# A change to a kernel

A Trainium2 kernel in Tile for eight cores. Each change is traced through the code before it is run; then its result is given, and at the end why.

## The inputs

From the reference program:

~~~python
kernel_name = 'mk_adaln_d1_jaxref_r8_efa4a6'
~~~

The reference program's inputs, by name, type and shape, before any split over the cores:

~~~text
L0_attn_x: bfloat16 [2, 1024, 256]
L0_attn_g_norm: bfloat16 [256]
L0_attn_Wq: bfloat16 [256, 2048]
L0_attn_Wkv: bfloat16 [256, 256]
L0_attn_Wout: bfloat16 [2048, 256]
L0_attn_g_out: bfloat16 [256]
L0_ffn_router_w: bfloat16 [8, 256]
L0_ffn_w1: bfloat16 [8, 352, 256]
L0_ffn_w2: bfloat16 [8, 256, 176]
L0_c: bfloat16 [2, 256]
L0_wmod: bfloat16 [256, 1536]
~~~

## The kernel

This version passes the check below.

~~~python
import concourse.tile as tile
import concourse.bass as bass
from concourse import mybir
from concourse.masks import make_identity
BF = mybir.dt.bfloat16
F16 = mybir.dt.float16
F32 = mybir.dt.float32
U32 = mybir.dt.uint32
AF = mybir.ActivationFunctionType
OP = mybir.AluOpType
AX = mybir.AxisListType
ET = mybir.EngineType
_ALL = ("core_a", "core_b", "hbm")
GROUPS = [list(range(8))]
def input_shard_spec():
    return {
        "L0_attn_x": (None, _ALL, None),
        "L0_ffn_w1": (_ALL, None, None),
        "L0_ffn_w2": (_ALL, None, None),
    }
def kernel(tc, ins, outs):
    nc = tc.nc
    from contextlib import ExitStack
    with ExitStack() as ctx:
        sb = ctx.enter_context(tc.sbuf_pool(name="sb", bufs=1))
        wk = ctx.enter_context(tc.sbuf_pool(name="wk", bufs=2))
        dram = ctx.enter_context(tc.tile_pool(name="dram", bufs=1, space=bass.MemoryType.DRAM))
        psS = ctx.enter_context(tc.psum_pool(name="psS", bufs=3))
        psO = ctx.enter_context(tc.psum_pool(name="psO", bufs=2))
        psM = ctx.enter_context(tc.psum_pool(name="psM", bufs=3))
        modd = dram.tile([4, 2, 256], F32, name="modd")
        every = [sb.tile([128, 8, 258], F16, name=f"every{b}") for b in range(2)]
        W1 = sb.tile([128, 4, 1408], BF, name="W1")
        W2d = dram.tile([8, 2, 88, 256], BF, name="W2d")
        fall = [sb.tile([128, 8, 258], BF, name="fall0")]
        fpart = [sb.tile([32, 8, 256], BF, name=f"fpart{i}") for i in range(4)]
        fslow = [sb.tile([128, 8, 256], BF, name=f"fslow{b}") for b in range(2)]
        cc = ctx.enter_context(tc.collective(
            replica_groups=GROUPS, sems=11,
            shared_outs=[every[0][:], every[1][:], W1[:], W2d[:], fall[0][:], *(t[:] for t in fpart), fslow[0][:], fslow[1][:]]))
        _body(tc, nc, ins, outs[0], sb, wk, psS, psO, psM, every, W1, W2d, modd, fall, fpart, fslow, cc)
def _body(tc, nc, ins, out, sb, wk, psS, psO, psM, every, W1, W2d, modd, fall, fpart, fslow, cc):
    from contextlib import ExitStack
    order = ExitStack()
    order.enter_context(tc.manual_schedule(engines={ET.PE, ET.Activation, ET.DVE, ET.Pool, ET.SP}))
    x_d, wmod_d, c_d = ins["L0_attn_x"], ins["L0_wmod"], ins["L0_c"]
    V, S, G, PE = nc.vector, nc.scalar, nc.gpsimd, nc.tensor
    def pm(shape, dt=F32, name="pm"):
        return psM.tile(shape, dt, tag="pm", name=name)
    def pS(shape, dt=F32, name="s"):
        return psS.tile(shape, dt, tag="s", name=name)
    def pO(shape, dt=F32, name="o"):
        return psO.tile(shape, dt, tag="o", name=name)
    x = sb.tile([128, 2, 256], BF, name="x")
    nc.sync.dma_start(out=x[:], in_=x_d.rearrange("b p c -> p b c"))
    cT = sb.tile([128, 2, 2], BF, name="cT")
    nc.scalar.dma_start(out=cT[:], in_=c_d.rearrange("b (k p) -> p b k", p=128))
    wm0 = sb.tile([128, 2, 512], BF, name="wm0")
    wmr = wmod_d.rearrange("(k p) n -> p k n", p=128)
    for cols in (slice(256, 512), slice(0, 256)):
        nc.sync.dma_start(out=wm0[:, :, cols], in_=wmr[:, :, cols])
    gn = sb.tile([128, 2], BF, name="gn")
    nc.sync.dma_start(out=gn[:], in_=ins["L0_attn_g_norm"].rearrange("(k p) -> p k", p=128))
    wkv = sb.tile([128, 2, 256], BF, name="wkv")
    nc.sync.dma_start(out=wkv[:], in_=ins["L0_attn_Wkv"].rearrange("(k p) n -> p k n", p=128))
    wq = sb.tile([128, 2, 2048], BF, name="wq")
    wqr = ins["L0_attn_Wq"].rearrange("(k p) n -> p k n", p=128)
    for i in range(2):
        nc.sync.dma_start(out=wq[:, :, 1024 * i:1024 * i + 1024], in_=wqr[:, :, 1024 * i:1024 * i + 1024])
    w1o = sb.tile([88, 4, 256], BF, name="w1o")
    nc.sync.dma_start(out=w1o[:], in_=ins["L0_ffn_w1"][0].rearrange("(t p) c -> p t c", p=88))
    w2o = sb.tile([128, 2, 176], BF, name="w2o")
    nc.sync.dma_start(out=w2o[:], in_=ins["L0_ffn_w2"][0].rearrange("(t p) c -> p t c", p=128))
    rw8 = sb.tile([8, 256], BF, name="rw8")
    nc.sync.dma_start(out=rw8[:], in_=ins["L0_ffn_router_w"][:, :])
    go = sb.tile([128, 2], BF, name="go")
    nc.sync.dma_start(out=go[:], in_=ins["L0_attn_g_out"].rearrange("(k p) -> p k", p=128))
    dz = sb.tile([128, 512], BF, name="dz")
    V.memset(dz[:], 0.0)
    mhalf = sb.tile([128, 4], F32, name="mhalf")
    V.memset(mhalf[:], -0.5)
    send = [sb.tile([128, 258], F16, name=f"send{b}") for b in range(2)]
    for b in range(2):
        V.memset(send[b][:, 256:258], 1.0)
    warm = sb.tile([128, 1], F32, name="warm")
    S.activation(out=warm[:], in_=dz[:, 0:1], func=AF.Tanh)
    idb = sb.tile([128, 128], BF, name="idb")
    make_identity(nc, idb[:])
    idh = sb.tile([128, 128], F16, name="idh")
    V.tensor_copy(idh[:], idb[:])
    iota8 = sb.tile([128, 8], F32, name="iota8")
    G.iota(iota8[:], [[1, 8]], base=0, channel_multiplier=0, allow_small_or_imprecise_dtypes=True)
    ones = sb.tile([128, 1], BF, name="ones")
    V.memset(ones[:], 1.0)
    dps = pS([128, 512], name="dummy")
    def dummies(n, w=512):
        for _ in range(n):
            PE.matmul(dps[:, 0:w], dz[:, 0:128], dz[:, 0:w], start=True, stop=True)
    dummies(6)
    def stats(src, name):
        st = sb.tile([128, 6], F32, name="st_" + name)
        V.bn_stats(st[:], src)
        mv = sb.tile([128, 2], F32, name="mv_" + name)
        V.bn_aggr(mv[:], st[:])
        return mv
    def rsq(out_ap, src, eps):
        n = src.shape[-1]
        e = wk.tile([128, n], F32, name="rsq_e", bufs=6)
        V.tensor_scalar(e[:], src, eps, None, OP.add)
        G.tensor_tensor(out_ap, e[:], mhalf[:, 0:n], OP.pow)
    r1 = [sb.tile([128, 1], F32, name=f"r1_{b}") for b in range(2)]
    xc = [sb.tile([128, 256], F32, name=f"xc{b}") for b in range(2)]
    st0 = sb.tile([128, 6], F32, name="st_h1_0")
    V.bn_stats(st0[:], x[:, 0, :])
    th = sb.tile([128, 2, 2], F32, name="th")
    S.activation(out=th[:], in_=cT[:], func=AF.Tanh, scale=0.5)
    chc = sb.tile([128, 2, 2], F32, name="chc")
    V.tensor_scalar(chc[:], cT[:], 0.5, None, OP.mult)
    mv0 = sb.tile([128, 2], F32, name="mv_h1_0")
    V.bn_aggr(mv0[:], st0[:])
    sc = sb.tile([128, 2, 2], F16, name="sc")
    V.scalar_tensor_tensor(sc[:], th[:], 1.0, chc[:], OP.add, OP.mult)
    rsq(r1[0][:], mv0[:, 1:2], 1e-5)
    V.tensor_scalar(xc[0][:], x[:, 0, :], mv0[:, 0:1], None, OP.subtract)
    def mod_mm(dst, b, w, col):
        for k in range(2):
            PE.matmul(dst, sc[:, b, k:k + 1].to_broadcast([128, 128]), w[:, k, col:col + dst.shape[-1]],
                      start=(k == 0), stop=(k == 1))
    CA = [None, None]
    SA = [None, None]
    for b in range(2):
        al = pO if b == 0 else pS
        CA[b] = al([128, 256], name=f"ca{b}")
        mod_mm(CA[b][:], b, wm0, 256)
        SA[b] = al([128, 256], name=f"sa{b}")
        mod_mm(SA[b][:], b, wm0, 0)
    dummies(6, 256)
    xnT = [[sb.tile([128, 128], F16, name=f"xnT{b}{k}") for k in range(2)] for b in range(2)]
    epsk = [sb.tile([128, 1], F32, name=f"epsk{b}") for b in range(2)]
    epsq = [sb.tile([128, 1], F32, name=f"epsq{b}") for b in range(2)]
    r2 = [sb.tile([128, 1], F32, name=f"r2_{b}") for b in range(2)]
    z = [sb.tile([128, 256], F32, name=f"z{b}") for b in range(2)]
    hh = [sb.tile([128, 256], F32, name=f"h{b}") for b in range(2)]
    hs = [sb.tile([128, 1], F32, name=f"hs{b}") for b in range(2)]
    xn = [sb.tile([128, 256], F16, name=f"xn{b}") for b in range(2)]
    def z_op(b):
        V.scalar_tensor_tensor(z[b][:], CA[b][:], 1.0, xc[b][:], OP.add, OP.mult)
    def h_op(b):
        V.scalar_tensor_tensor(hh[b][:], z[b][:], r1[b][:], SA[b][:], OP.mult, OP.add, accum_out=hs[b][:])
    def hs_op(b):
        V.tensor_scalar(hs[b][:], hs[b][:], 1.0 / 256, None, OP.mult)
    def xn_op(b):
        V.tensor_scalar(xn[b][:], hh[b][:], hs[b][:], None, OP.subtract)
    gnf = sb.tile([128, 2], F32, name="gnf")
    def xnT_op(b):
        tp = [pm([128, 128], F16, name=f"xnT_ps{k}") for k in range(2)]
        for k in range(2):
            PE.transpose(tp[k][:], xn[b][:, k * 128:(k + 1) * 128], idh[:])
        S.activation(out=xnT[b][0][:], in_=tp[0][:], func=AF.Copy, scale=gnf[:, 0:1])
        V.tensor_scalar(xnT[b][1][:], tp[1][:], gnf[:, 1:2], None, OP.mult)
    def h_stats(b):
        h_stats2(b, stats(hh[b][:], f"h2_{b}"))
    def h_stats2(b, mv):
        rsq(r2[b][:], mv[:, 1:2], 1e-5)
        V.tensor_scalar(epsk[b][:], mv[:, 1:2], 1e-5, 6.25e-14, OP.add, OP.mult)
        V.tensor_scalar(epsq[b][:], mv[:, 1:2], 1e-5, 2.0 ** -12 * 1e-12, OP.add, OP.mult)
    KV = [None, None]
    RK = [sb.tile([128, 1], F32, name=f"rk{b}") for b in range(2)]
    ssk = [sb.tile([128, 1], F32, name=f"ssk{b}") for b in range(2)]
    kn = [sb.tile([128, 128], F16, name=f"kn{b}") for b in range(2)]
    def kv_mm(b):
        KV[b] = pm([128, 256], name="kv_ps")
        for k in range(2):
            PE.matmul(KV[b][:], xnT[b][k][:], wkv[:, k, :], start=(k == 0), stop=(k == 1))
        sqk = sb.tile([128, 128], F32, name=f"sqk{b}")
        S.activation(out=sqk[:], in_=KV[b][:, 0:128], func=AF.Square, scale=0.25, accum_out=ssk[b][:])
    def v_op(b):
        V.tensor_scalar(send[b][:, 128:256], KV[b][:, 128:256], r2[b][:], None, OP.mult)
    ok = sb.tile([128, 48], F32, name="ok")
    def k_check(b):
        V.scalar_tensor_tensor(send[b][:, 257:258], ssk[b][:], RK[b][:], RK[b][:], OP.mult, OP.mult)
    def q_check(b, j, ss, r):
        c = ok[:, 16 * b + 4 * j:16 * b + 4 * j + 4]
        G.tensor_tensor(c, ss, r, OP.mult)
        G.tensor_tensor(c, c, r, OP.mult)
    def kn_op(b):
        V.tensor_scalar(kn[b][:], KV[b][:, 0:128], RK[b][:], None, OP.mult)
    def kT_op(b):
        kt = pm([128, 128], F16, name="kT_ps")
        PE.transpose(kt[:], kn[b][:], idh[:])
        V.tensor_copy(send[b][:, 0:128], kt[:])
    def head_send(b):
        cc.remote_dma_broadcast_einops(every[b][:], send[b][:], remote_sem=cc.sems[b], repeat="R p f -> S p R f")
        cc.wait_inc(cc.sems[b], 16, acquire=[every[b][:]])
    qT = [[sb.tile([128, 4, 128], F16, name=f"qT{b}{j}") for j in range(4)] for b in range(2)]
    def q_mm(b, j, alloc):
        qp = alloc([128, 4, 128], name="q_ps")
        for k in range(2):
            PE.matmul(qp[:], xnT[b][k][:], wq[:, k, j * 512:(j + 1) * 512], start=(k == 0), stop=(k == 1))
        return qp
    def q_rest(b, j, qp):
        sq = wk.tile([128, 4, 128], F32, name="sq")
        S.activation(out=sq[:], in_=qp[:], func=AF.Square, scale=0.25)
        yield
        yield
        ss = wk.tile([128, 4], F32, name="ss", bufs=4)
        V.tensor_reduce(ss[:], sq[:], axis=AX.X, op=OP.add)
        yield
        r = wk.tile([128, 4], F32, name="rq", bufs=4)
        rsq(r[:], ss[:], epsq[b][:])
        yield
        yield
        yield
        yield
        qn = wk.tile([128, 4, 128], F16, name="qn", bufs=3)
        V.tensor_tensor(qn[:], qp[:], r[:].unsqueeze(2).to_broadcast([128, 4, 128]), OP.mult)
        yield
        yield
        tp = pm([128, 4, 128], F16, name="qT_ps")
        for h in range(4):
            PE.transpose(tp[:, h, :], qn[:, h, :], idh[:])
        yield
        V.tensor_copy(qT[b][j][:], tp[:])
        q_check(b, j, ss[:], r[:])
        yield
    def q_chunk(b, j):
        qp = q_mm(b, j, pm)
        yield
        yield from q_rest(b, j, qp)
    def run(g, n=99):
        for _ in range(n):
            if next(g, 0) == 0:
                return
    st1 = sb.tile([128, 6], F32, name="st_h1_1")
    V.bn_stats(st1[:], x[:, 1, :])
    z_op(0)
    mv1 = sb.tile([128, 2], F32, name="mv_h1_1")
    V.bn_aggr(mv1[:], st1[:])
    h_op(0)
    rsq(r1[1][:], mv1[:, 1:2], 1e-5)
    V.tensor_copy(gnf[:], gn[:])
    hs_op(0)
    V.tensor_scalar(xc[1][:], x[:, 1, :], mv1[:, 0:1], None, OP.subtract)
    xn_op(0)
    sth = sb.tile([128, 6], F32, name="st_h2_0")
    V.bn_stats(sth[:], hh[0][:])
    xnT_op(0)
    mvh = sb.tile([128, 2], F32, name="mv_h2_0")
    V.bn_aggr(mvh[:], sth[:])
    z_op(1)
    h_stats2(0, mvh)
    kv_mm(0)
    q0 = q_mm(0, 0, pO)
    ss = sb.tile([128, 4], F32, name="ss0")
    sq = sb.tile([128, 4, 128], F32, name="sq0")
    rq = sb.tile([128, 4], F32, name="rq0")
    qn = sb.tile([128, 4, 128], F16, name="qn0")
    for h in range(4):
        S.activation(out=sq[:, h, :], in_=q0[:, h, :], func=AF.Square, scale=0.25, accum_out=ss[:, h:h + 1])
    rsq(RK[0][:], ssk[0][:], epsk[0][:])
    v_op(0)
    rsq(rq[:, 0:2], ss[:, 0:2], epsq[0][:])
    kn_op(0)
    k_check(0)
    rsq(rq[:, 2:4], ss[:, 2:4], epsq[0][:])
    kT_op(0)
    head_send(0)
    q1 = q_mm(0, 1, pO)
    wm1 = sb.tile([128, 2, 1024], BF, name="wm1")
    V.memset(wm1[0:1, 0, 0:1], 0.0)
    nc.sync.dma_start(out=wm1[:], in_=wmr[:, :, 512:1536])
    w1t = sb.tile([128, 2, 352], BF, name="w1t")
    w2t = sb.tile([88, 2, 256], BF, name="w2t")
    W2 = sb.tile([128, 11, 256], BF, name="W2")
    rwT = sb.tile([128, 2, 8], BF, name="rwT")
    p1 = pm([128, 2, 352], BF, name="w1_ps")
    for k in range(2):
        for t in range(4):
            PE.transpose(p1[:, k, t * 88:(t + 1) * 88], w1o[:, t, k * 128:(k + 1) * 128], idb[0:88, 0:88])
    def q0_norm(i):
        V.tensor_tensor(qn[:, 2 * i:2 * i + 2, :], q0[:, 2 * i:2 * i + 2, :],
                        rq[:, 2 * i:2 * i + 2].unsqueeze(2).to_broadcast([128, 2, 128]), OP.mult)
        qt0 = pm([128, 2, 128], F16, name="qT_ps")
        for h in range(2):
            PE.transpose(qt0[:, h, :], qn[:, 2 * i + h, :], idh[:])
        return qt0
    q1r = q_rest(0, 1, q1)
    run(q1r, 1)
    qt0 = q0_norm(0)
    S.activation(out=w1t[:], in_=p1[:], func=AF.Copy)
    p2 = pm([88, 2, 256], BF, name="w2_ps")
    for t in range(2):
        for hh_ in range(2):
            PE.transpose(p2[:, t, hh_ * 128:(hh_ + 1) * 128], w2o[:, hh_, t * 88:(t + 1) * 88], idb[:])
    V.tensor_copy(qT[0][0][:, 0:2, :], qt0[:])
    S.activation(out=w2t[:], in_=p2[:], func=AF.Copy)
    rt = pm([128, 2, 8], BF, name="rw_ps")
    for k in range(2):
        PE.transpose(rt[:, k, :], rw8[:, k * 128:(k + 1) * 128], idb[0:8, 0:8])
    S.activation(out=rwT[:], in_=rt[:], func=AF.Copy)
    qt0 = q0_norm(1)
    q_check(0, 0, ss[:], rq[:])
    V.tensor_copy(qT[0][0][:, 2:4, :], qt0[:])
    h_op(1)
    run(q1r, 2)
    hs_op(1)
    run(q1r, 4)
    xn_op(1)
    def head_b():
        xnT_op(1)
        yield
        yield
        h_stats(1)
        yield
        yield
        kv_mm(1)
        yield
        yield
        rsq(RK[1][:], ssk[1][:], epsk[1][:])
        yield
        yield
        v_op(1)
        k_check(1)
        yield
        kn_op(1)
        yield
        yield
        yield
        kt = pm([128, 128], F16, name="kT_ps")
        PE.transpose(kt[:], kn[1][:], idh[:])
        yield
        yield
        V.tensor_copy(send[1][:, 0:128], kt[:])
        head_send(1)
        V.tensor_copy(wo[0:1, 0, 0:1], send[1][0:1, 0:1])
        nc.sync.dma_start(out=wo[:], in_=ins["L0_attn_Wout"].rearrange("(k p) n -> p k n", p=128))
        yield
    wo = sb.tile([128, 16, 256], BF, name="wo")
    esel = sb.tile([128, 1408], F16, name="esel")
    wpad = [sb.tile([128, 128], F16, name=f"wpad{b}") for b in range(2)]
    def esel_prep():
        for b in range(2):
            G.memset(wpad[b][:], 0.0)
        G.memset(esel[:], 1.0)
        for _ in range(8):
            yield
        G.affine_select(out=esel[:], in_=esel[:], pattern=[[1, 1408]], compare_op=OP.is_ge, fill=0.0, base=0, channel_multiplier=-176)
        for _ in range(8):
            yield
        G.affine_select(out=esel[:], in_=esel[:], pattern=[[-1, 1408]], compare_op=OP.is_ge, fill=0.0, base=175, channel_multiplier=176)
        yield
    W2g = sb.tile([128, 11, 256], F16, name="W2g")
    def w2_scale():
        for m in range(11):
            G.tensor_tensor(W2g[:, m, :], W2[:, m, :], GB[:, 1, :], OP.mult)
            yield
    MR = sb.tile([128, 4, 2, 256], F32, name="MR")
    G1, GB, SB, CB = (MR[:, v, :, :] for v in range(4))
    def mod_late():
        col = pm([128, 4, 2, 2], name="col")
        mms = [(v, k, kc) for v in range(4) for k in range(2) for kc in range(2)]
        for v, k, kc in mms:
            c0 = (0, 768, 256, 512)[v] + 128 * k
            PE.matmul(col[:, v, :, k], wm1[:, kc, c0:c0 + 128], sc[:, :, kc],
                      start=((v, k, kc) == mms[0]), stop=((v, k, kc) == mms[-1]), skip_group_check=True)
            if k == 1 and kc == 1 and v in (0, 1, 2):
                yield
        yield
        yield
        f = sb.tile([128, 4, 2, 2], F32, name="fs_f")
        u = sb.tile([128, 2, 2, 2], F32, name="fs_u")
        V.tensor_scalar(u[:], col[:, 0:2], -0.25, 0.25, OP.max, OP.min)
        s = sb.tile([128, 2, 2, 2], F32, name="fs_s")
        V.tensor_scalar(s[:], col[:, 0:2], 0.0, 0.5, OP.is_ge, OP.mult)
        V.tensor_tensor(u[:], col[:, 0:2], u[:], OP.subtract)
        V.tensor_copy(f[:, 2, :, :], col[:, 2, :, :])
        V.tensor_scalar(f[:, 3, :, :], col[:, 3, :, :], 1.0, None, OP.add)
        yield
        V.scalar_tensor_tensor(f[:, 0:2], s[:], -0.25, u[:], OP.add, OP.add)
        yield
        V.tensor_tensor(f[:, 0, :, :], f[:, 0, :, :], go[:].unsqueeze(1).to_broadcast([128, 2, 2]), OP.mult)
        yield
        hi = sb.tile([128, 16], F16, name="fs_hi")
        V.tensor_copy(hi[:], f[:].rearrange("p v b k -> p (v b k)"))
        yield
        lo = sb.tile([128, 16], F16, name="fs_lo")
        V.tensor_tensor(lo[:], f[:].rearrange("p v b k -> p (v b k)"), hi[:], OP.subtract)
        yield
        yield
        m = pm([16, 128], name="m1")
        PE.matmul(m[:], hi[:], idh[:], start=True, stop=False)
        PE.matmul(m[:], lo[:], idh[:], start=False, stop=True)
        yield
        rows = sb.tile([16, 128], F32, name="rows")
        V.tensor_copy(rows[:], m[:])
        nc.sync.dma_start(out=modd[:].rearrange("v b (k c) -> (v b k) c", k=2), in_=rows[:])
        nc.sync.dma_start(out=MR[:], in_=modd[:].unsqueeze(0).to_broadcast([128, 4, 2, 256]))
        yield
    def expert_send():
        cc.remote_dma_broadcast_einops(
            W1[:].rearrange("p a (r i) -> p a r i", r=8), w1t[:].rearrange("p k (a i) -> p (k a) i", a=2),
            remote_sem=cc.sems[2], repeat="R p a i -> S p a R i")
        yield
        cc.remote_dma_broadcast_einops(
            W2d[:], w2t[:], remote_sem=cc.sems[3], repeat="R p t h -> S R t p h")
        cc.wait_inc(cc.sems[2], 16, acquire=[W1[:]])
        yield
    def w2_load():
        cc.wait_inc(cc.sems[3], 16, acquire=[W2d[:]])
        nc.sync.dma_start(out=W2[:], in_=W2d[:].rearrange("r t p h -> (r t p) h").rearrange("(m q) h -> q m h", q=128))
        yield
    OT = [sb.tile([128, 16, 128], F16, name=f"OT{b}") for b in range(2)]
    Y = [None, None]
    def outproj(b, heads):
        for h in heads:
            PE.matmul(Y[b][:], OT[b][:, h, :], wo[:, h, :], start=(h == 0), stop=(h == 15))
    def group_norm(g, o, on):
        i = 2 * (g % 2)
        rl = wk.tile([128, 2, 1], F32, name="rl")
        V.reciprocal(rl[:], o[:, :, 128:129])
        V.tensor_tensor(on[:, i:i + 2, :], o[:, :, 0:128], rl[:].to_broadcast([128, 2, 128]), OP.mult)
    def group_post(b, g, o, on):
        yield
        group_norm(g, o, on)
        yield
        if g % 2 == 0 and not (b == 1 and g == 6):
            return
        hs_ = range(4) if g != 7 or b == 0 else range(2, 4)
        if b == 1 and g == 6:
            hs_ = range(2)
        yield
        if not (b == 1 and g >= 6):
            yield
        tp = pm([128, len(hs_), 128], F16, name="oT_ps")
        for a, h in enumerate(hs_):
            PE.transpose(tp[:, a, :], on[:, h, :], idh[:])
        yield
        h0 = 4 * (g // 2) + hs_[0]
        V.tensor_copy(OT[b][:, h0:h0 + len(hs_), :], tp[:])
        yield
    X1 = sb.tile([128, 2, 256], F32, name="X1")
    hT = [sb.tile([128, 2, 128], F16, name=f"hT{b}") for b in range(2)]
    wT = [sb.tile([128, 128], F16, name=f"wT{b}") for b in range(2)]
    def post_ln(b):
        y = Y[b]
        mv = stats(y[:], f"o1_{b}")
        r = sb.tile([128, 1], F32, name=f"ro1_{b}")
        rsq(r[:], mv[:, 1:2], 1e-5)
        t = wk.tile([128, 256], F32, name="t_o")
        V.scalar_tensor_tensor(t[:], y[:], mv[:, 0:1], G1[:, b, :], OP.subtract, OP.mult)
        yield
        yield
        V.scalar_tensor_tensor(X1[:, b, :], t[:], r[:], x[:, b, :], OP.mult, OP.add)
        mv2 = stats(X1[:, b, :], f"o2_{b}")
        rr = sb.tile([128, 1], F32, name=f"ro2_{b}")
        rsq(rr[:], mv2[:, 1:2], 1e-5)
        t2 = wk.tile([128, 256], F32, name="t_o2")
        V.scalar_tensor_tensor(t2[:], X1[:, b, :], mv2[:, 0:1], CB[:, b, :], OP.subtract, OP.mult)
        yield
        yield
        h = wk.tile([128, 256], F16, name="h_o")
        V.scalar_tensor_tensor(h[:], t2[:], rr[:], SB[:, b, :], OP.mult, OP.add)
        yield
        yield
        yield
        tp = [pm([128, 128], F16, name=f"hT_ps{k}") for k in range(2)]
        for k in range(2):
            PE.transpose(tp[k][:], h[:, k * 128:(k + 1) * 128], idh[:])
        S.activation(out=hT[b][:, 0, :], in_=tp[0][:], func=AF.Copy)
        V.tensor_copy(hT[b][:, 1, :], tp[1][:])
        yield
        yield
    def router(b, scale=0.25):
        lp = pm([128, 8], name="lg_ps")
        for k in range(2):
            PE.matmul(lp[:], hT[b][:, k, :], rwT[:, k, :], start=(k == 0), stop=(k == 1))
        yield
        m8 = wk.tile([128, 8], F32, name="m8")
        i8 = wk.tile([128, 8], U32, name="i8")
        V.max_with_indices(m8[:], i8[:], lp[:])
        d = wk.tile([128, 1], F32, name="dlt")
        V.tensor_tensor(d[:], m8[:, 0:1], m8[:, 1:2], OP.subtract)
        e = wk.tile([128, 2, 8], F32, name="e12")
        V.tensor_tensor(e[:], iota8[:].unsqueeze(1).to_broadcast([128, 2, 8]),
                        i8[:, 0:2].unsqueeze(2).to_broadcast([128, 2, 8]), OP.is_equal)
        tt = wk.tile([128, 1], F32, name="tt")
        S.activation(out=tt[:], in_=d[:], func=AF.Tanh, scale=0.5)
        yield
        ed = wk.tile([128, 8], F32, name="ed")
        V.tensor_tensor(ed[:], e[:, 0, :], e[:, 1, :], OP.subtract)
        es = wk.tile([128, 8], F32, name="es")
        V.tensor_tensor(es[:], e[:, 0, :], e[:, 1, :], OP.add)
        yield
        V.scalar_tensor_tensor(wpad[b][:, 0:8], ed[:], tt[:], es[:], OP.mult, OP.add)
        yield
        yield
        wp = pm([128, 128], F16, name="wT_ps")
        PE.transpose(wp[:], wpad[b][:], idh[:])
        yield
        V.tensor_scalar(wT[b][:], wp[:], scale, None, OP.mult)
        yield
    act = [sb.tile([128, 11, 128], BF, name=f"act{b}") for b in range(2)]
    wr = sb.tile([128, 11, 128], BF, name="wr")
    def moe_a_mm(j0, c):
        gu = pm([128, 2, 2, 128], name="gu_ps")
        for a in range(2):
            for i in range(c):
                for k in range(2):
                    PE.matmul(gu[:, a, i, :], W1[:, 2 * k + a, (j0 + i) * 128:(j0 + i + 1) * 128], hT[0][:, k, :],
                              start=(k == 0 and i == 0 and a == 0), stop=(k == 1 and i == c - 1 and a == 1),
                              skip_group_check=True)
        return gu
    def moe_a_evac(c, gu):
        t = wk.tile([128, 2, 128], F32, name="ta", bufs=3)
        S.activation(out=t[:, 0:c, :], in_=gu[:, 0, 0:c, :], func=AF.Tanh, scale=0.5)
        ub = wk.tile([128, 2, 128], BF, name="uba", bufs=6)
        S.activation(out=ub[:, 0:c, :], in_=gu[:, 1, 0:c, :], func=AF.Copy)
        return t, ub
    def moe_a_s(c, gu, t):
        s1 = wk.tile([128, 2, 128], BF, name="sa_", bufs=6)
        V.scalar_tensor_tensor(s1[:, 0:c, :], t[:, 0:c, :], 1.0, gu[:, 0, 0:c, :], OP.add, OP.mult)
        return s1
    def moe_a_act(j0, c, s1, ub):
        u1 = wk.tile([128, 2, 128], BF, name="ua_", bufs=3)
        G.tensor_tensor(u1[:, 0:c, :], ub[:, 0:c, :], wr[:, j0:j0 + c, :], OP.mult)
        G.tensor_tensor(act[0][:, j0:j0 + c, :], s1[:, 0:c, :], u1[:, 0:c, :], OP.mult)
    half = []
    ready = []
    def moe_a_pairs(js):
        for j0 in js:
            gu = moe_a_mm(j0, 2)
            yield
            t, ub = moe_a_evac(2, gu)
            yield
            half.append((j0, 2, moe_a_s(2, gu, t), ub))
            yield
    def moe_a_w():
        for m0, n in CH:
            wp = pm([128, 4, 128], name="w_ps")
            for i in range(n):
                PE.matmul(wp[:, i, :], esel[:, (m0 + i) * 128:(m0 + i + 1) * 128], wT[0][:],
                          start=(i == 0), stop=(i == n - 1), skip_group_check=True)
            yield
            S.activation(out=wr[:, m0:m0 + n, :], in_=wp[:, 0:n, :], func=AF.Copy)
            ready.append(m0 + n)
            yield
    def moe_a_products():
        for _ in range(4):
            while not (half and ready and ready[-1] > half[0][0]):
                yield
            moe_a_act(*half.pop(0))
            yield
    CH = [(0, 4), (4, 4), (8, 3)]
    def moe_half(b, a, m0, n, dst):
        for i in range(n):
            for k in range(2):
                PE.matmul(dst[:, i, :], W1[:, 2 * k + a, (m0 + i) * 128:(m0 + i + 1) * 128], hT[b][:, k, :],
                          start=(k == 0 and i == 0), stop=(k == 1 and i == n - 1), skip_group_check=True)
    def moe_silu(m0, n, alloc):
        gp = alloc([128, 4, 128], name="g_ps")
        moe_half(1, 0, m0, n, gp)
        s1 = wk.tile([128, 4, 128], BF, name="s1", bufs=3)
        S.activation(out=s1[:, 0:n, :], in_=gp[:, 0:n, :], func=AF.Silu)
        return s1
    def moe_g(b, m0, n, alloc):
        gp = alloc([128, 4, 128], name="g_ps")
        moe_half(b, 0, m0, n, gp)
        t = wk.tile([128, 4, 128], F32, name="mt", bufs=3)
        S.activation(out=t[:, 0:n, :], in_=gp[:, 0:n, :], func=AF.Tanh, scale=0.5)
        return gp, t
    def moe_u(b, m0, n, alloc):
        up = alloc([128, 4, 128], name="u_ps")
        moe_half(b, 1, m0, n, up)
        ub = wk.tile([128, 4, 128], BF, name="ub", bufs=3)
        S.activation(out=ub[:, 0:n, :], in_=up[:, 0:n, :], func=AF.Copy)
        return ub
    def moe_s(m0, n, gp, t):
        s1 = wk.tile([128, 4, 128], BF, name="s1", bufs=3)
        V.scalar_tensor_tensor(s1[:, 0:n, :], t[:, 0:n, :], 1.0, gp[:, 0:n, :], OP.add, OP.mult)
        return s1
    def moe_m(m0, n, s1, ub):
        m1 = wk.tile([128, 4, 128], BF, name="m1_", bufs=3)
        V.tensor_tensor(m1[:, 0:n, :], s1[:, 0:n, :], ub[:, 0:n, :], OP.mult)
        return m1
    def moe_w(b, m0, n, alloc):
        wp = alloc([128, 4, 128], name="w_ps")
        for i in range(n):
            PE.matmul(wp[:, i, :], esel[:, (m0 + i) * 128:(m0 + i + 1) * 128], wT[b][:],
                      start=(i == 0), stop=(i == n - 1), skip_group_check=True)
        return wp
    def down_mm(b, y2, m0, n):
        w = W2g if b else W2
        for m in range(m0, m0 + n):
            PE.matmul(y2[:], act[b][:, m, :], w[:, m, :], start=(m == 0), stop=(m == 10))
    fins = [sb.tile([128, 258], BF, name="fin0")]
    def guard():
        for b in range(2):
            V.tensor_copy(ok[:, 32 + 8 * b:40 + 8 * b], every[b][:, :, 257])
            yield
        V.tensor_scalar(ok[:], ok[:], 4.0, None, OP.is_le)
        yield
        V.memset(fins[0][:, 257:258], 0.0)
        V.tensor_reduce(fins[0][:, 256:257], ok[:], axis=AX.X, op=OP.min)
        yield
    def fin_send(b, fin, dst, sem):
        cc.remote_dma_broadcast_einops(dst[:], fin[:], remote_sem=sem, repeat="R p f -> S p R f")
        cc.wait_inc(sem, 16, acquire=[dst[:]])
        nc.sync.dma_start(out=out[b].rearrange("(r p) c -> p r c", p=128), in_=dst[:, :, 0:256])
    def fin_op(b, y2):
        fh = sb.tile([128, 256], BF, name="finh")
        for i in range(4):
            rows = slice(32 * i, 32 * i + 32)
            V.tensor_tensor(fh[rows, :], y2[rows, :], X1[rows, b, :], OP.add)
            sem = cc.sems[(5, 8, 9, 10)[i]]
            cc.remote_dma_broadcast_einops(fpart[i][:], fh[rows, :], remote_sem=sem, repeat="R p f -> S p R f")
            cc.wait_inc(sem, 16, acquire=[fpart[i][:]])
        for i in range(4):
            nc.sync.dma_start(out=out[b].rearrange("(r i p) c -> i p r c", i=4, p=32)[i], in_=fpart[i][:])
    steps = [(b, g, j) for b in range(2) for g in range(8) for j in range(4)]
    N = len(steps)
    P = [None] * N
    def qk(i):
        b, g, j = steps[i]
        s = pS([128, 2, 2, 128], name="s")
        for u in range(2):
            PE.matmul(s[:, u, :, :], every[b][:, 2 * j + u, 0:128], qT[b][g // 2][:, 2 * (g % 2):2 * (g % 2) + 2, :],
                      start=(u == 0), stop=(u == 1), skip_group_check=True)
        p = wk.tile([128, 2, 2, 128], BF, name="p", bufs=4)
        S.activation(out=p[:], in_=s[:], func=AF.Exp)
        P[i] = p
    def chain(*gs):
        for g in gs:
            yield from g
    def post_a():
        Y[0] = pm([128, 256], name="y_ps0")
        outproj(0, range(12))
        yield
        outproj(0, range(12, 16))
        yield
        yield from post_ln(0)
        active.append(chain(router(0), moe_a_w()))
        active.append(chain(moe_a_pairs((0, 2, 4, 6))))
        active.append(moe_a_products())
    starts = {
        0: [q1r, q_chunk(0, 2), head_b()],
        6: [esel_prep(), q_chunk(0, 3)],
        13: [mod_late()],
        4: [expert_send()],
        18: [w2_load()],
        14: [q_chunk(1, 0)],
        20: [q_chunk(1, 1)],
        25: [q_chunk(1, 2)],
        30: [q_chunk(1, 3)],
        36: [post_a()],
        39: [w2_scale()],
        48: [guard()],
    }
    active = []
    qk(0)
    qk(1)
    o = None
    for i in range(N):
        b, g, j = steps[i]
        if i + 2 < N:
            qk(i + 2)
        if j == 0:
            o = pO([128, 2, 129], name="o")
        for u in range(2):
            for h in range(2):
                PE.matmul(o[:, h, :], P[i][:, u, h, :], every[b][:, 2 * j + u, 128:257],
                          start=(j == 0 and u == 0 and h == 0), stop=(j == 3 and u == 1 and h == 1),
                          skip_group_check=True)
        if j == 3:
            if g % 2 == 0:
                on = wk.tile([128, 4, 128], F16, name="on")
            active.insert(0, group_post(b, g, o, on))
        active += starts.get(i, [])
        for f in list(active):
            if next(f, 0) == 0:
                active.remove(f)
    dps2 = pS([128, 512], name="dummy2")
    def dummies2(n, w=512):
        for _ in range(n):
            PE.matmul(dps2[:, 0:w], dz[:, 0:128], dz[:, 0:w], start=True, stop=True)
    last, *others = active
    run(last, 2)
    Y[1] = pS([128, 256], name="y_ps1")
    outproj(1, range(10))
    run(last, 1)
    outproj(1, range(10, 14))
    run(last)
    outproj(1, range(14, 16))
    S.activation(out=warm[:], in_=dz[:, 0:1], func=AF.Silu)
    ln = post_ln(1)
    for f in others:
        run(f)
    gu4 = moe_a_mm(8, 2)
    gu5 = moe_a_mm(10, 1)
    t5, ub5 = moe_a_evac(1, gu5)
    t4, ub4 = moe_a_evac(2, gu4)
    run(ln, 1)
    s5 = moe_a_s(1, gu5, t5)
    moe_a_act(10, 1, s5, ub5)
    ua4 = wk.tile([128, 2, 128], BF, name="ua_", bufs=3)
    G.tensor_tensor(ua4[:], ub4[:], wr[:, 8:10, :], OP.mult)
    run(ln, 2)
    s4 = moe_a_s(2, gu4, t4)
    G.tensor_tensor(act[0][:, 8:10, :], s4[:], ua4[:], OP.mult)
    run(ln, 2)
    y2a = pO([128, 256], name="y2_ps")
    down_mm(0, y2a, 0, 8)
    dummies2(8)
    run(ln, 3)
    down_mm(0, y2a, 8, 3)
    run(ln)
    rt = router(1, 0.5)
    run(rt, 1)
    (a0, n0), (a1, n1), (a2, n2) = CH
    ysb = wk.tile([128, 256], F32, name="ysb")
    S.activation(out=ysb[:], in_=y2a[:], func=AF.Copy)
    t_f = wk.tile([128, 256], F32, name="t_f")
    G.tensor_tensor(t_f[:], ysb[:], GB[:, 0, :], OP.mult)
    G.tensor_tensor(fins[0][:, 0:256], t_f[:], X1[:, 0, :], OP.add)
    fin_send(0, fins[0], fall[0], cc.sems[4])
    run(rt, 1)
    s0 = moe_silu(a0, n0, pS)
    run(rt, 3)
    u0 = moe_u(1, a0, n0, pS)
    s1_ = moe_silu(a1, n1, pS)
    run(rt)
    def w_rows(m0, n):
        wp = moe_w(1, m0, n, pm)
        wrb = wk.tile([128, 4, 128], BF, name="wrb", bufs=3)
        S.activation(out=wrb[:, 0:n, :], in_=wp[:, 0:n, :], func=AF.Copy)
        return wrb
    def act_op(m0, n, m, w):
        V.tensor_tensor(act[1][:, m0:m0 + n, :], m[:, 0:n, :], w[:, 0:n, :], OP.mult)
    u1 = pO([128, 4, 128], name="u_ps")
    moe_half(1, 1, a1, n1, u1)
    w0 = w_rows(a0, n0)
    m0_ = moe_m(a0, n0, s0, u0)
    m1_ = moe_m(a1, n1, s1_, u1)
    act_op(a0, n0, m0_, w0)
    s2_ = moe_silu(a2, n2, pO)
    w1 = w_rows(a1, n1)
    w2 = w_rows(a2, n2)
    u2 = pS([128, 4, 128], name="u_ps")
    moe_half(1, 1, a2, n2, u2)
    m2_ = moe_m(a2, n2, s2_, u2)
    act_op(a1, n1, m1_, w1)
    act_op(a2, n2, m2_, w2)
    bad = sb.tile([128, 1], BF, name="bad")
    okr = sb.tile([128, 1], F32, name="okr")
    V.tensor_reduce(okr[:], fall[0][:, :, 256], axis=AX.X, op=OP.min)
    V.tensor_scalar(bad[:], okr[:], 1.0, None, OP.is_lt)
    y2 = pS([128, 256], name="y2_ps")
    down_mm(1, y2, 0, 11)
    nbad = pm([1, 1], name="nbad")
    PE.matmul(nbad[:], bad[:], ones[:], start=True, stop=True)
    fin_op(1, y2)
    nbi = sb.tile([1, 1], mybir.dt.int32, name="nbi")
    V.tensor_copy(nbi[:], nbad[:])
    order.close()
    rv = nc.values_load(nbi[0:1, 0:1], min_val=0, max_val=128)
    def slow_attention(b):
        for h in range(16):
            sp = [pS([128, 4, 128], name="s") for _ in range(2)]
            m2 = wk.tile([128, 2], F32, name="sl_m2")
            for u in range(2):
                PE.matmul(sp[u][:], qT[b][h // 4][:, h % 4, :], every[b][:, 4 * u:4 * u + 4, 0:128], start=True, stop=True)
                V.tensor_reduce(m2[:, u:u + 1], sp[u][:], axis=AX.XY, op=OP.max)
            nm = wk.tile([128, 1], F32, name="sl_nm")
            V.tensor_tensor(nm[:], m2[:, 0:1], m2[:, 1:2], OP.max)
            V.tensor_scalar(nm[:], nm[:], -1.0, None, OP.mult)
            p = wk.tile([128, 8, 128], F16, name="sl_p")
            l2 = wk.tile([128, 2], F32, name="sl_l2")
            for u in range(2):
                S.activation(out=p[:, 4 * u:4 * u + 4, :], in_=sp[u][:], func=AF.Exp, bias=nm[:], accum_out=l2[:, u:u + 1])
            rl = wk.tile([128, 1], F32, name="sl_rl")
            V.tensor_tensor(rl[:], l2[:, 0:1], l2[:, 1:2], OP.add)
            V.reciprocal(rl[:], rl[:])
            tp = pm([128, 8, 128], F16, name="sl_pT")
            for k in range(8):
                PE.transpose(tp[:, k, :], p[:, k, :], idh[:])
            pT = wk.tile([128, 8, 128], F16, name="sl_pTs")
            V.tensor_copy(pT[:], tp[:])
            o = pO([128, 128], name="sl_o")
            for k in range(8):
                PE.matmul(o[:], pT[:, k, :], every[b][:, k, 128:256], start=(k == 0), stop=(k == 7))
            on = wk.tile([128, 128], F16, name="sl_on")
            V.tensor_scalar(on[:], o[:], rl[:], None, OP.mult)
            tp2 = pm([128, 128], F16, name="sl_oT")
            PE.transpose(tp2[:], on[:], idh[:])
            V.tensor_copy(OT[b][:, h, :], tp2[:])
    with tc.If(rv > 0):
        for b in range(2):
            slow_attention(b)
            Y[b] = pm([128, 256], name="sl_y")
            outproj(b, range(16))
            run(post_ln(b))
            run(router(b))
            for m0, n in CH:
                g = moe_g(b, m0, n, pS)
                u = moe_u(b, m0, n, pS)
                w = moe_w(b, m0, n, pO)
                ms = moe_m(m0, n, moe_s(m0, n, *g), u)
                V.tensor_tensor(act[b][:, m0:m0 + n, :], ms[:, 0:n, :], w[:, 0:n, :], OP.mult)
            y2 = pO([128, 256], name="sl_y2")
            for m in range(11):
                PE.matmul(y2[:], act[b][:, m, :], W2[:, m, :], start=(m == 0), stop=(m == 10))
            t = wk.tile([128, 256], F32, name="t_f")
            V.tensor_tensor(t[:], y2[:], GB[:, b, :], OP.mult)
            fin = sb.tile([128, 256], BF, name=f"sl_fin{b}")
            V.tensor_tensor(fin[:], t[:], X1[:, b, :], OP.add)
            fin_send(b, fin, fslow[b], cc.sems[6 + b])
~~~

## The check

Each version is built for the chip and then run in the instruction-level simulator with its race detector on. The run must end, and the outputs must be finite and agree with the reference within bounds. A version can fail by a data race, a semaphore race, a deadlock, NaN or inf, wrong values, a read of memory that it has not written, or a refusal by the build. The simulator fills memory that was never written with NaN and refuses most reads of bytes that still belong to an earlier tile. Tile gives a tile its slot at its first write; tiles of one tag take their slots in the order in which the code first writes them, while other ready work may be reordered; a deadlock over slots is found when the kernel is built. The race detector takes semaphore waits and drains, with what follows from them, as order. Queue order serves between TensorE's matmuls and transposes, except in the row-tile case below; on another engine it does not order a compute instruction's write after an earlier compute instruction's read, whatever the distance. It also counts as data races, when nothing orders them, two engines on one PSUM bank and 32-partition quadrant, reads included; two matmuls from different row tiles of one tiling mode into one bank and quadrant; and two Pool instructions in which different Q7 cores both read or both write the same 16 partitions, the cores being counted from each operand's start partition. A wait on an engine's compute instruction covers its earlier compute instructions. Most reads of SBUF or PSUM bytes last written under another tensor's name are refused, padding included.

## Change 1, to the kernel above

~~~diff
--- before.py
+++ after.py
@@ -29,14 +29,14 @@
         psO = ctx.enter_context(tc.psum_pool(name="psO", bufs=2))
         psM = ctx.enter_context(tc.psum_pool(name="psM", bufs=3))
         modd = dram.tile([4, 2, 256], F32, name="modd")
-        every = [sb.tile([128, 8, 258], F16, name=f"every{b}") for b in range(2)]
+        every = [sb.tile([128, 8, (262, 258)[b]], F16, name=f"every{b}") for b in range(2)]
         W1 = sb.tile([128, 4, 1408], BF, name="W1")
         W2d = dram.tile([8, 2, 88, 256], BF, name="W2d")
         fall = [sb.tile([128, 8, 258], BF, name="fall0")]
-        fpart = [sb.tile([32, 8, 256], BF, name=f"fpart{i}") for i in range(4)]
+        fpart = [sb.tile([64, 8, 256], BF, name=f"fpart{i}") for i in range(2)]
         fslow = [sb.tile([128, 8, 256], BF, name=f"fslow{b}") for b in range(2)]
         cc = ctx.enter_context(tc.collective(
-            replica_groups=GROUPS, sems=11,
+            replica_groups=GROUPS, sems=9,
             shared_outs=[every[0][:], every[1][:], W1[:], W2d[:], fall[0][:], *(t[:] for t in fpart), fslow[0][:], fslow[1][:]]))
         _body(tc, nc, ins, outs[0], sb, wk, psS, psO, psM, every, W1, W2d, modd, fall, fpart, fslow, cc)
 def _body(tc, nc, ins, out, sb, wk, psS, psO, psM, every, W1, W2d, modd, fall, fpart, fslow, cc):
@@ -52,13 +52,14 @@
     def pO(shape, dt=F32, name="o"):
         return psO.tile(shape, dt, tag="o", name=name)
     x = sb.tile([128, 2, 256], BF, name="x")
-    nc.sync.dma_start(out=x[:], in_=x_d.rearrange("b p c -> p b c"))
+    nc.sync.dma_start(out=x[:, 0, :], in_=x_d[0])
     cT = sb.tile([128, 2, 2], BF, name="cT")
     nc.scalar.dma_start(out=cT[:], in_=c_d.rearrange("b (k p) -> p b k", p=128))
     wm0 = sb.tile([128, 2, 512], BF, name="wm0")
     wmr = wmod_d.rearrange("(k p) n -> p k n", p=128)
-    for cols in (slice(256, 512), slice(0, 256)):
-        nc.sync.dma_start(out=wm0[:, :, cols], in_=wmr[:, :, cols])
+    nc.sync.dma_start(out=wm0[:, :, 256:512], in_=wmr[:, :, 256:512])
+    nc.sync.dma_start(out=wm0[:, :, 0:256], in_=wmr[:, :, 0:256])
+    nc.sync.dma_start(out=x[:, 1, :], in_=x_d[1])
     gn = sb.tile([128, 2], BF, name="gn")
     nc.sync.dma_start(out=gn[:], in_=ins["L0_attn_g_norm"].rearrange("(k p) -> p k", p=128))
     wkv = sb.tile([128, 2, 256], BF, name="wkv")
@@ -79,7 +80,7 @@
     V.memset(dz[:], 0.0)
     mhalf = sb.tile([128, 4], F32, name="mhalf")
     V.memset(mhalf[:], -0.5)
-    send = [sb.tile([128, 258], F16, name=f"send{b}") for b in range(2)]
+    send = [sb.tile([128, (262, 258)[b]], F16, name=f"send{b}") for b in range(2)]
     for b in range(2):
         V.memset(send[b][:, 256:258], 1.0)
     warm = sb.tile([128, 1], F32, name="warm")
@@ -165,26 +166,26 @@
         V.tensor_scalar(epsk[b][:], mv[:, 1:2], 1e-5, 6.25e-14, OP.add, OP.mult)
         V.tensor_scalar(epsq[b][:], mv[:, 1:2], 1e-5, 2.0 ** -12 * 1e-12, OP.add, OP.mult)
     KV = [None, None]
-    RK = [sb.tile([128, 1], F32, name=f"rk{b}") for b in range(2)]
-    ssk = [sb.tile([128, 1], F32, name=f"ssk{b}") for b in range(2)]
+    RK = [send[0][:, 258:260].bitcast(F32), sb.tile([128, 1], F32, name="rk1")[:]]
+    ssk = [send[0][:, 260:262].bitcast(F32), sb.tile([128, 1], F32, name="ssk1")[:]]
     kn = [sb.tile([128, 128], F16, name=f"kn{b}") for b in range(2)]
     def kv_mm(b):
         KV[b] = pm([128, 256], name="kv_ps")
         for k in range(2):
             PE.matmul(KV[b][:], xnT[b][k][:], wkv[:, k, :], start=(k == 0), stop=(k == 1))
         sqk = sb.tile([128, 128], F32, name=f"sqk{b}")
-        S.activation(out=sqk[:], in_=KV[b][:, 0:128], func=AF.Square, scale=0.25, accum_out=ssk[b][:])
+        S.activation(out=sqk[:], in_=KV[b][:, 0:128], func=AF.Square, scale=0.25, accum_out=ssk[b])
     def v_op(b):
         V.tensor_scalar(send[b][:, 128:256], KV[b][:, 128:256], r2[b][:], None, OP.mult)
     ok = sb.tile([128, 48], F32, name="ok")
     def k_check(b):
-        V.scalar_tensor_tensor(send[b][:, 257:258], ssk[b][:], RK[b][:], RK[b][:], OP.mult, OP.mult)
+        V.scalar_tensor_tensor(send[b][:, 257:258], ssk[b], RK[b], RK[b], OP.mult, OP.mult)
     def q_check(b, j, ss, r):
         c = ok[:, 16 * b + 4 * j:16 * b + 4 * j + 4]
         G.tensor_tensor(c, ss, r, OP.mult)
         G.tensor_tensor(c, c, r, OP.mult)
     def kn_op(b):
-        V.tensor_scalar(kn[b][:], KV[b][:, 0:128], RK[b][:], None, OP.mult)
+        V.tensor_scalar(kn[b][:], KV[b][:, 0:128], RK[b], None, OP.mult)
     def kT_op(b):
         kt = pm([128, 128], F16, name="kT_ps")
         PE.transpose(kt[:], kn[b][:], idh[:])
@@ -233,38 +234,39 @@
                 return
     st1 = sb.tile([128, 6], F32, name="st_h1_1")
     V.bn_stats(st1[:], x[:, 1, :])
+    V.tensor_copy(gnf[:], gn[:])
     z_op(0)
+    h_op(0)
     mv1 = sb.tile([128, 2], F32, name="mv_h1_1")
     V.bn_aggr(mv1[:], st1[:])
-    h_op(0)
+    hs_op(0)
     rsq(r1[1][:], mv1[:, 1:2], 1e-5)
-    V.tensor_copy(gnf[:], gn[:])
-    hs_op(0)
-    V.tensor_scalar(xc[1][:], x[:, 1, :], mv1[:, 0:1], None, OP.subtract)
     xn_op(0)
     sth = sb.tile([128, 6], F32, name="st_h2_0")
     V.bn_stats(sth[:], hh[0][:])
     xnT_op(0)
     mvh = sb.tile([128, 2], F32, name="mv_h2_0")
     V.bn_aggr(mvh[:], sth[:])
-    z_op(1)
+    kv_mm(0)
     h_stats2(0, mvh)
-    kv_mm(0)
+    V.tensor_copy(kn[0][:], KV[0][:, 0:128])
     q0 = q_mm(0, 0, pO)
+    kt0 = pm([128, 128], F16, name="kT_ps")
+    PE.transpose(kt0[:], kn[0][:], idh[:])
     ss = sb.tile([128, 4], F32, name="ss0")
     sq = sb.tile([128, 4, 128], F32, name="sq0")
     rq = sb.tile([128, 4], F32, name="rq0")
     qn = sb.tile([128, 4, 128], F16, name="qn0")
     for h in range(4):
         S.activation(out=sq[:, h, :], in_=q0[:, h, :], func=AF.Square, scale=0.25, accum_out=ss[:, h:h + 1])
-    rsq(RK[0][:], ssk[0][:], epsk[0][:])
+    rsq(RK[0], ssk[0], epsk[0][:])
     v_op(0)
+    V.tensor_copy(send[0][:, 0:128], kt0[:])
+    head_send(0)
     rsq(rq[:, 0:2], ss[:, 0:2], epsq[0][:])
-    kn_op(0)
-    k_check(0)
+    V.tensor_scalar(xc[1][:], x[:, 1, :], mv1[:, 0:1], None, OP.subtract)
     rsq(rq[:, 2:4], ss[:, 2:4], epsq[0][:])
-    kT_op(0)
-    head_send(0)
+    z_op(1)
     q1 = q_mm(0, 1, pO)
     wm1 = sb.tile([128, 2, 1024], BF, name="wm1")
     V.memset(wm1[0:1, 0, 0:1], 0.0)
@@ -287,6 +289,7 @@
     q1r = q_rest(0, 1, q1)
     run(q1r, 1)
     qt0 = q0_norm(0)
+    h_op(1)
     S.activation(out=w1t[:], in_=p1[:], func=AF.Copy)
     p2 = pm([88, 2, 256], BF, name="w2_ps")
     for t in range(2):
@@ -301,7 +304,6 @@
     qt0 = q0_norm(1)
     q_check(0, 0, ss[:], rq[:])
     V.tensor_copy(qT[0][0][:, 2:4, :], qt0[:])
-    h_op(1)
     run(q1r, 2)
     hs_op(1)
     run(q1r, 4)
@@ -316,7 +318,7 @@
         kv_mm(1)
         yield
         yield
-        rsq(RK[1][:], ssk[1][:], epsk[1][:])
+        rsq(RK[1], ssk[1], epsk[1][:])
         yield
         yield
         v_op(1)
@@ -594,9 +596,13 @@
             PE.matmul(y2[:], act[b][:, m, :], w[:, m, :], start=(m == 0), stop=(m == 10))
     fins = [sb.tile([128, 258], BF, name="fin0")]
     def guard():
-        for b in range(2):
-            V.tensor_copy(ok[:, 32 + 8 * b:40 + 8 * b], every[b][:, :, 257])
-            yield
+        rk0 = every[0][:, :, 258:260].bitcast(F32)
+        kk = wk.tile([128, 8, 1], F32, name="kk")
+        V.tensor_tensor(kk[:], every[0][:, :, 260:262].bitcast(F32), rk0, OP.mult)
+        yield
+        V.tensor_tensor(ok[:, 32:40].unsqueeze(2), kk[:], rk0, OP.mult)
+        V.tensor_copy(ok[:, 40:48], every[1][:, :, 257])
+        yield
         V.tensor_scalar(ok[:], ok[:], 4.0, None, OP.is_le)
         yield
         V.memset(fins[0][:, 257:258], 0.0)
@@ -608,14 +614,14 @@
         nc.sync.dma_start(out=out[b].rearrange("(r p) c -> p r c", p=128), in_=dst[:, :, 0:256])
     def fin_op(b, y2):
         fh = sb.tile([128, 256], BF, name="finh")
-        for i in range(4):
-            rows = slice(32 * i, 32 * i + 32)
+        for i in range(2):
+            rows = slice(64 * i, 64 * i + 64)
             V.tensor_tensor(fh[rows, :], y2[rows, :], X1[rows, b, :], OP.add)
-            sem = cc.sems[(5, 8, 9, 10)[i]]
+            sem = cc.sems[(5, 8)[i]]
             cc.remote_dma_broadcast_einops(fpart[i][:], fh[rows, :], remote_sem=sem, repeat="R p f -> S p R f")
             cc.wait_inc(sem, 16, acquire=[fpart[i][:]])
-        for i in range(4):
-            nc.sync.dma_start(out=out[b].rearrange("(r i p) c -> i p r c", i=4, p=32)[i], in_=fpart[i][:])
+        for i in range(2):
+            nc.sync.dma_start(out=out[b].rearrange("(r i p) c -> i p r c", i=2, p=64)[i], in_=fpart[i][:])
     steps = [(b, g, j) for b in range(2) for g in range(8) for j in range(4)]
     N = len(steps)
     P = [None] * N
@@ -626,7 +632,11 @@
             PE.matmul(s[:, u, :, :], every[b][:, 2 * j + u, 0:128], qT[b][g // 2][:, 2 * (g % 2):2 * (g % 2) + 2, :],
                       start=(u == 0), stop=(u == 1), skip_group_check=True)
         p = wk.tile([128, 2, 2, 128], BF, name="p", bufs=4)
-        S.activation(out=p[:], in_=s[:], func=AF.Exp)
+        if b == 0:
+            for u in range(2):
+                S.activation(out=p[:, u], in_=s[:, u], func=AF.Exp, scale=every[0][:, 2 * j + u, 258:260].bitcast(F32))
+        else:
+            S.activation(out=p[:], in_=s[:], func=AF.Exp)
         P[i] = p
     def chain(*gs):
         for g in gs:
@@ -763,11 +773,22 @@
     order.close()
     rv = nc.values_load(nbi[0:1, 0:1], min_val=0, max_val=128)
     def slow_attention(b):
+        kS = every[b]
+        if b == 0:
+            kS = W2g[:, 0:4, :].rearrange("p a (b c) -> p (a b) c", c=128)
+            for k in range(8):
+                kp = pm([128, 128], F16, name="sl_kp")
+                PE.transpose(kp[:], every[0][:, k, 0:128], idh[:])
+                ks = wk.tile([128, 128], F16, name="sl_ks")
+                V.tensor_scalar(ks[:], kp[:], every[0][:, k, 258:260].bitcast(F32), None, OP.mult)
+                kp2 = pm([128, 128], F16, name="sl_kp")
+                PE.transpose(kp2[:], ks[:], idh[:])
+                V.tensor_copy(kS[:, k, :], kp2[:])
         for h in range(16):
             sp = [pS([128, 4, 128], name="s") for _ in range(2)]
             m2 = wk.tile([128, 2], F32, name="sl_m2")
             for u in range(2):
-                PE.matmul(sp[u][:], qT[b][h // 4][:, h % 4, :], every[b][:, 4 * u:4 * u + 4, 0:128], start=True, stop=True)
+                PE.matmul(sp[u][:], qT[b][h // 4][:, h % 4, :], kS[:, 4 * u:4 * u + 4, 0:128], start=True, stop=True)
                 V.tensor_reduce(m2[:, u:u + 1], sp[u][:], axis=AX.XY, op=OP.max)
             nm = wk.tile([128, 1], F32, name="sl_nm")
             V.tensor_tensor(nm[:], m2[:, 0:1], m2[:, 1:2], OP.max)
~~~

### Trace

1. Hunks in order.
- `every[0]` widens to 262 columns, `fpart` becomes two 64-row tiles, `sems=9`.
- The `x` load splits into two DMAs, the second after `wm0`.
- `send[0]` widens to 262 columns. `RK[0]` and `ssk[0]` become fp32 views of columns 258:260 and 260:262; `RK[1]` and `ssk[1]` become APs of own tiles.
- `kv_mm`, `k_check` and `kn_op` drop their `[:]`.
- Head 0: Vector order changes, `kn[0]` becomes a raw fp16 copy, a new `kt0` takes the `pm` tag, `k_check(0)` goes, and `head_send(0)` moves ahead of the `rq` work. `h_op(1)` also moves up.
- `guard` computes batch 0's check from received data.
- `fin_op` runs two trips of 64 rows on semaphores 5 and 8.
- `qk` splits batch 0's Exp by `u` with a pointer scale.
- `slow_attention(0)` rebuilds scaled keys in `W2g`.

2. Semaphores and final parts. Indices used are 0, 1 (heads), 2, 3 (experts), 4 (`fin0`), 5 and 8 (`fin_op`), 6 and 7 (slow path). The largest is 8, so `sems=9` covers all, and no index serves two broadcasts. Trip 0 handles rows 0:64, trip 1 rows 64:128; `fh`, `y2` and `X1` start together at 0 or 64. Each trip sends `[64,256]` into `[64,8,256]`. The output view has `i=2, p=64`, which gives row r*128+i*64+p, the right token. Each part is acquired before its output DMA.

3. Alignment of the views. A `send[0]` row is 524 bytes; column 258 starts at byte 516 = 4·129 and column 260 at 520 = 4·130. In `every[0]`, block r adds 524r = 4·131r, so every view stays on 4 bytes. The Trainium skill requires a start at a multiple of the element size, which holds provided the tile base does. The strided view `[128,8,2]` becomes fp32 `[128,8,1]` with step 131; 262 is even, so the step is whole.

4. Are all 262 columns of `send[0]` written before the broadcast? 0:128 comes from `V.tensor_copy(send[0][:, 0:128], kt0[:])`, 128:256 from `v_op(0)`, 256:258 from the memset, 258:260 from the Pool `pow` in `rsq(RK[0], ...)`, and 260:262 from the Square's `accum_out`. All five precede `head_send(0)` in the code and overlap its source, so Tile tracks them as producers. None reads an unwritten column. The writers touch disjoint bytes.

5. Does any fp32 half seen as F16 matter? The broadcast moves F16 columns whose 16-bit patterns are arbitrary, and some low halves will look like NaN. It is a same-dtype copy. Arithmetic readers take 0:128, 128:257 or the fp32 bitcast; none reads 258:262 as F16. Whether the simulator inspects copied values for NaN is not printed; that remains a residual risk.

6. Head 0 dataflow. Vector: `gnf`, `z_op(0)`, `h_op(0)`, `mv1`, `hs_op(0)`, `xn_op(0)`. `xnT_op(0)` uses `gnf` after its copy. `h_stats2(0, mvh)` writes `epsk`, `epsq` and `r2` before `rsq(RK[0]...)` and `v_op(0)`. `xc[1]` is written before `z_op(1)`, which is before `h_op(1)`, before `hs_op(1)`; `mv1` and `r1[1]` are earlier still. `x[:, 1, :]` is loaded later, but its first reader `bn_stats(st1)` carries the dependency on that DMA. No read has lost its writer.

7. PSUM slots. `pO`: `ca0`, `sa0`; `q0` takes the slot freed by `z_op(0)`, `q1` that freed by `h_op(0)`. `pm`: `xnT_ps0`, `xnT_ps1`, `kv_ps` fill three; `kt0` needs the slot ScalarE frees by copying `tp[0]`; `p1` the one Vector frees; the first `qt0` needs `kv_ps`, last read by the Square, the `kn[0]` copy and `v_op(0)`, all ahead. `p2` uses `kt0`'s slot after its copy to `send`. `pS`: dummy, `ca1`, `sa1`; `z_op(1)` and `h_op(1)` come before `qk(0)`. No cycle forms. ScalarE and Vector both read `KV[0]`'s bank; Tile tracks engine pairs on a bank and orders them.

8. Earlier `head_send(0)`: could its wait block its own producers? The broadcast needs `kt0`'s copy, `v_op` and `RK`, all before it on every core. The later `rq` operations feed only local queries. Every core can send before waiting, so moving the wait up only delays work.

9. Scores. In `qk`, the stationary is `every[0][:, 2j+u, 0:128]`, so output partitions are keys of core 2j+u. Step 0 (j=0) uses blocks 0, 1; step 14 (g=3, j=2) blocks 4, 5; step 31 (j=3) blocks 6, 7. The scale `every[0][:, 2 * j + u, 258:260]` has the same block and key partition, so Exp(RK·q·k) equals the old Exp(q·(k·RK)). Both Exp halves fill `p`'s two `u` blocks before the AV matmuls read them. A `[128,1]` pointer scale is legal for ACTIVATE. The AV operand 128:257 still ends at the ones column 256. Batch 1 keeps scaled keys through `kn_op(1)`. Raw k in fp16 has relative rounding like that of scaled k, for ordinary magnitudes.

10. `guard`: `kk` is ssk·rk and `ok[:, 32:40]` is ssk·rk², the old quantity. Columns 40:48 still come from `every[1]` column 257, which `k_check(1)` fills. Shapes in the two products are `[128,8,1]` throughout. The yields stay at four, so the memset and min still run on time.

11. Slow path. `every[0][:, k, 0:128]` is [d, key]; the transpose puts keys on partitions, the scale applies per key, and the second transpose restores [d, key]. `kS` is `[128,8,128]` over 1024 columns of `W2g`, F16 like `qT`. `W2g`'s normal reader `down_mm(1, ...)` precedes the If, and the slow down-projection uses `W2`, so the overwrite loses nothing. `sl_kp` pairs fit three `pm` slots. SBUF falls: `fpart` saves 8 KiB per partition, against well under 1 KiB of additions.

12. Weighing. No printed line gives an unordered access, a lost writer, a reused semaphore or a slot cycle. The riskiest new access is the per-key scale read through the bitcast of `every[0]`; it is closed by `cc.wait_inc(cc.sems[b], 16, acquire=[every[b][:]])` together with the matching index `2 * j + u`. What remains is how the simulator treats fp32 bits carried as F16. The forecast is a pass.

Verdict before the run: it passes the check (chance of passing: 77 in 100).

### Result

The version produced NaN or inf.

~~~text
concourse.bass_interp.WorkerFailure: Worker process crashed during simulation: 5 (exit code 1)
Worker 5 raised bass_rust.NonfiniteError: send0_153 has 9 nan elements, 0.026836832061068704%
~~~

## Trying a fix

Step 5 names this as a residual risk. `send0_153` is `send[0]`: 9 NaN elements of 128·262 = 33536 F16 elements are the printed 0.0268368 percent. The count spans all columns, so the refused access is the broadcast in `head_send(0)`; it has to carry columns 258:262 as fp32 words.

~~~diff
--- before.py
+++ after.py
@@ -192,5 +192,8 @@
         V.tensor_copy(send[b][:, 0:128], kt[:])
     def head_send(b):
-        cc.remote_dma_broadcast_einops(every[b][:], send[b][:], remote_sem=cc.sems[b], repeat="R p f -> S p R f")
+        dst, src = every[b][:], send[b][:]
+        if b == 0:
+            dst, src = dst.bitcast(F32), src.bitcast(F32)
+        cc.remote_dma_broadcast_einops(dst, src, remote_sem=cc.sems[b], repeat="R p f -> S p R f")
         cc.wait_inc(cc.sems[b], 16, acquire=[every[b][:]])
     qT = [[sb.tile([128, 4, 128], F16, name=f"qT{b}{j}") for j in range(4)] for b in range(2)]
~~~

Batch 0 travels as 131 fp32 words per row: the two statistics whole, the rest as F16 pairs. A finite upper F16 has a clear exponent bit, so no such pair forms an fp32 NaN or infinity. Bytes, the count of 16 and the acquired buffer are unchanged. The risks are a collective that refuses a bitcast shared destination, and a later fault in the scale or `guard` views; both seem smaller than the cure's likelihood. Chance of passing: 79 in 100.

The patched version passed the check.

The run confirms that the F16 view of the copied statistics was what the check refused; the patched version was not run on a chip. The patch only quiets the check: the same bytes move, and the broadcast no longer has batch 0's F16 values judged as F16. The message names no instruction, so "the refused access is the broadcast" was inferred. "It has to carry columns 258:262 as fp32 words" names one cure, and only the checker asks for any.

## Why change 1 failed

The deciding rule comes from the message and the run together: an access is judged for NaN by the dtype it is made in. `send[0]` is still declared F16 in the patched version, and the fp32 view of it passes.

`RK[0]` and `ssk[0]` each put 32 bits into two F16 elements. The upper half would read as an F16 NaN or inf only for an enormous fp32 value. The lower half is arbitrary mantissa bits. An F16 NaN needs five exponent bits all one and a nonzero fraction: 2·1023 of 65,536 patterns, about 3.1%. Over 2·128 = 256 lower halves about 8 are expected. Before the change both statistics had F32 tiles of their own, and `send[0]` held only F16 values.

On a chip only the checker objects: the push keeps one dtype, and the printed computing readers of those columns use fp32.

The trace in hindsight. Step 5 reached the place and left it open: "Whether the simulator inspects copied values for NaN is not printed; that remains a residual risk." It had already seen that low halves would look like NaN, then set that against the absence of an F16 arithmetic reader, and step 12 forecast a pass.

The check lists "NaN or inf" as a failure apart from "wrong values", and the message shows that a tile that is not an output is judged too, so harmless use downstream does not close the question. The chance that 256 such halves hold no NaN pattern is around 0.03%, before counting the other seven cores. Step 5 said "some low halves" and gave no count, so a failure that was near-certain once the simulator inspects an F16 read was carried as a small risk.

Step 3's alignment arithmetic (516 and 520 bytes, steps of 131 words) is right; it shows that the views are legal, not that the F16 reading is finite. The patched version rests on the same alignment for its view of whole rows as 131 fp32 words.

Step 8 is wrong that moving the wait up "only delays work". `cc.wait_inc` as used here executes nothing and holds no engine; this core's later accesses of `every[0]` wait for the count. Its "feed only local queries" also leaves out `q_check(0, 0, ss[:], rq[:])`, which takes `rq` into `ok` and so into the later broadcast of `fins[0]`; `head_send(0)` needs neither. Its conclusion that the move is safe stands, and the fault lies elsewhere.

To carry over. When fp32 values are packed by bitcast into a tile declared F16 and their columns are then read as F16, by a copy or a broadcast too, count how many 16-bit halves would be F16 NaN or inf, since this simulator judges finiteness by the dtype of the access. Broadcasting the same bytes through an F32 view of source and destination passed here; it changes what the checker sees, not what moves.
